# A change to a kernel

A Trainium2 kernel in Tile. Each change is traced through the code before it is run; then its result is given, and at the end why.

## The inputs

The reference program's inputs, by name, type and shape:

~~~text
x: float32 [128, 64, 256]
adj: float32 [64, 64]
L0_gnn_W1: float32 [512, 256]
L0_gnn_b1: float32 [512]
L0_gnn_g1: float32 [512]
L0_gnn_be1: float32 [512]
L0_gnn_W2: float32 [256, 512]
L0_gnn_b2: float32 [256]
L0_gnn_g2: float32 [256]
L0_gnn_be2: float32 [256]
L1_gnn_Wc: float32 [256, 256]
L1_gnn_bc: float32 [256]
L1_gnn_g1: float32 [256]
L1_gnn_be1: float32 [256]
L1_gnn_Wq: float32 [256, 256]
L1_gnn_Wk: float32 [256, 256]
L1_gnn_Wv: float32 [256, 256]
L1_gnn_Wo: float32 [256, 256]
L1_gnn_bo: float32 [256]
L1_gnn_g2: float32 [256]
L1_gnn_be2: float32 [256]
L1_gnn_W1: float32 [256, 512]
L1_gnn_b1: float32 [512]
L1_gnn_W2: float32 [512, 256]
L1_gnn_b2: float32 [256]
L1_gnn_g3: float32 [256]
L1_gnn_be3: float32 [256]
L2_gnn_Wg0: float32 [256, 256]
L2_gnn_bg0: float32 [256]
L2_gnn_Wg1: float32 [256, 256]
L2_gnn_bg1: float32 [256]
L2_gnn_Wih: float32 [4, 1024, 256]
L2_gnn_Whh: float32 [4, 1024, 256]
L2_gnn_bih: float32 [4, 1024]
L2_gnn_bhh: float32 [4, 1024]
L3_gnn_W: float32 [256, 256]
L3_gnn_a: float32 [512, 1]
~~~

## The kernel

This version passes the check below. Parts that the changes do not touch are left out, as marked.

~~~python
import heapq
from contextlib import ExitStack
import concourse.bass as bass
import concourse.tile as tile
from concourse import mybir
from concourse._compat import with_exitstack
from concourse.masks import make_identity
F32 = mybir.dt.float32
AF = mybir.ActivationFunctionType
ALU = mybir.AluOpType
AX = mybir.AxisListType
PSUM = bass.MemoryType.PSUM
P = 128
B, N, D = 128, 64, 256
NBLK = 16
TB = 512
NT = 4
HID = 512
MS = 4
BIG = 3.0e38
EIG_STEPS = 26
TEMPS = 8
NG = 4
BG = B // NG
EPS = 1e-5
LAG, LAG_T = 0.06, 0.2
MARGIN = {"T": 2.0, "V": 0.5, "S": 0.5}
@with_exitstack
def kernel_body(ctx: ExitStack, tc: tile.TileContext, a: dict, out: bass.AP):
    nc = tc.nc
    V, S, G, T = nc.vector, nc.scalar, nc.gpsimd, nc.tensor
    def bc_mid(ap, n):
        return ap.unsqueeze(1).to_broadcast([ap.shape[0], n, ap.shape[1]])
    def bc_last(ap, n):
        return ap.unsqueeze(2).to_broadcast([ap.shape[0], ap.shape[1], n])
    def tm(s):
        return s.rearrange("p (t d) -> p t d", t=NT)
    def fm(s):
        return s.rearrange("p (c k) -> p c k", c=2)
# ... lines 40 to 44 left out
    class Stock:
        def __init__(self, items):
            self.items, self.free, self.shut = [], [], {}
            self.add(items, 0.0)
        def add(self, items, t, part=None):
            for it in items:
                heapq.heappush(self.free, (t, len(self.items)))
                self.items.append((it, part))
        def take(self):
            return heapq.heappop(self.free)[1]
        def __getitem__(self, j):
            return self.items[j][0]
        def give(self, j, t=None):
            if Clock.task is not None and self is mem:
                Clock.task[5] -= 1
            heapq.heappush(self.free, (Clock.end if t is None else t, j))
        def close(self, part):
            self.shut[part] = sum(1 for _, p in self.items if p == part)
        def withdraw(self, spared):
            for f in sorted(self.free, reverse=True):
                part = self.items[f[1]][1]
                if part in self.shut and spared():
                    self.free.remove(f)
                    heapq.heapify(self.free)
                    self.shut[part] -= 1
    class Stream:
        def __init__(self, width, prio, tasks, urgent=False):
            self.width, self.prio, self.tasks, self.n = width, prio, tasks, 0
            self.urgent = urgent
    done = {}
    def mark(*key):
        done[key] = Clock.end
    def ready(*keys):
        if all(k in done for k in keys):
            return max([0.0] + [done[k] for k in keys])
        return None
    def step(e, us, ps=0, sl=0, waits=True, at=None, tbl=None):
        return (e, us, ps, sl, waits, at, tbl)
    def flow(streams, margin):
# ... lines 84 to 105 left out
            def safe(r, sl):
                left = len(mem.free) - sl
                for short, held, rank in lack:
                    if r is not None and rank == r[0]:
                        short, held = short - sl, held + sl
                    if short > left:
                        return False
                    left += held
                return True
# ... lines 115 to 148 left out
    cp = ctx.enter_context(tc.tile_pool(name="const", bufs=1))
    big = ctx.enter_context(tc.tile_pool(name="big", bufs=1))
    dram = ctx.enter_context(tc.tile_pool(name="dram", bufs=1, space=bass.MemoryType.DRAM))
    psp = ctx.enter_context(tc.tile_pool(name="ps", bufs=1, space=PSUM))
    sm = ctx.enter_context(tc.tile_pool(name="small", bufs=6))
    def ctile(shape, name, pool=cp):
        return pool.tile(shape, F32, tag=name, name=name)
    Xp = [ctile([P, 2, NT * D], f"x{i}", big) for i in range(NBLK // 2)]
    Xs = [Xp[i // 2][:, i % 2, :] for i in range(NBLK)]
    X = [tm(s) for s in Xs]
    Hg = [ctile([P, 4 * NT * D], f"h{g}", big) for g in range(NG)]
    Hs = [Hg[i // 4][:, (i % 4) * NT * D : (i % 4 + 1) * NT * D] for i in range(NBLK)]
    H = [fm(s) for s in Hs]
    hT = [t.rearrange("p (c n b) -> p c n b", c=2, n=N) for t in Hg]
    XD = [dram.tile([P, NT, D], F32, tag=f"xd{i}", name=f"xd{i}") for i in range(NBLK)]
    PS = Stock([ctile([P, NT * D], f"ps{j}", psp) for j in range(4)])
    mem = Stock([ctile([P, NT * D], f"t{j}", big) for j in range(TEMPS)])
    WA = ctile([P, 4, 2 * D], "wA", big)
    WB = ctile([P, 4, 2 * D], "wB", big)
# ... lines 168 to 170 left out
    wp = c0.enter_context(tc.tile_pool(name="w_l0", bufs=1))
    bdA = ctile([P, P], "bdA", wp)
    bdAT = ctile([P, P], "bdAT")
    adj2 = ctile([P, N], "adj2", wp)
    halves = slice(0, N), slice(N, P)
# ... lines 176 to 185 left out
    ident = ctile([P, P], "ident")
# ... lines 187 to 191 left out
    AhT = ctile([P, P], "AhT", wp)
    LnT = ctile([P, P], "LnT")
    def stats(y):
        n = y.shape[1]
        st = sm.tile([P, n, 6], F32, tag="ln_st", name="ln_st")
        mv = sm.tile([P, n, 2], F32, tag="ln_mv", name="ln_mv")
        rs = sm.tile([P, n], F32, tag="ln_rs", name="ln_rs")
        for t in range(n):
            V.bn_stats(st[:, t, :], y[:, t, :])
            V.bn_aggr(mv[:, t, :], st[:, t, :])
        V.tensor_scalar(rs, mv[:, :, 1], EPS, None, ALU.add)
        return mv, rs
    def ln_steps(y):
        yield step("V", 2.45)
        mv, rs = stats(y)
        yield step("G", 1.0)
        G.tensor_tensor(rs, rs, neghalf[:, :NT], ALU.pow)
        yield step("V", 1.9)
        for t in range(NT):
            V.tensor_scalar(
                y[:, t, :], y[:, t, :], mv[:, t, 0:1], rs[:, t : t + 1], ALU.subtract, ALU.mult
            )
    def ln_affine_steps(y, g, b):
        yield step("V", 2.45)
        mv, rs = stats(y)
        yield step("G", 1.0)
        G.tensor_tensor(rs, rs, neghalf[:, :NT], ALU.pow)
        yield step("V", 3.4)
        for t in range(NT):
            V.scalar_tensor_tensor(y[:, t, :], y[:, t, :], mv[:, t, 0:1], g, ALU.subtract, ALU.mult)
            o = b if len(b.shape) == 2 else b[:, t, :]
            dst = y if len(b.shape) == 2 else b
            V.scalar_tensor_tensor(dst[:, t, :], y[:, t, :], rs[:, t : t + 1], o, ALU.mult, ALU.add)
    def ln_steps_act(y):
        n = y.shape[1]
        yield step("V", 0.6 * n)
        mv, rs = stats(y)
        yield step("G", 1.0)
        G.tensor_tensor(rs, rs, neghalf[:, :n], ALU.pow)
        yield step("V", 0.2)
        nm = sm.tile([P, n], F32, tag="ln_nm", name="ln_nm")
        V.scalar_tensor_tensor(nm, mv[:, :, 0], -1.0, rs, ALU.mult, ALU.mult)
        yield step("S", 0.6 * n)
        for t in range(n):
            S.activation(
                y[:, t, :], y[:, t, :], AF.Identity, scale=rs[:, t : t + 1], bias=nm[:, t : t + 1]
            )
    def aggregate(ps, y, mT):
        for c in range(2):
            for t in range(NT):
                T.matmul(
                    ps[:, c, t * P : (t + 1) * P],
                    y[:, t, c * P : (c + 1) * P],
                    mT,
                    start=True,
                    stop=True,
                )
    def to_fm(ps, y):
        for c in range(2):
            for t in range(y.shape[1]):
                T.transpose(ps[:, c, t * P : (t + 1) * P], y[:, t, c * P : (c + 1) * P], ident)
    def to_tm(ps, yT):
        for t in range(ps.shape[1]):
            for c in range(2):
                T.transpose(ps[:, t, c * P : (c + 1) * P], yT[:, c, t * P : (t + 1) * P], ident)
    def mm_fm(ps, w, yT, nk, off=0):
        for c in range(2):
            for k in range(nk):
                T.matmul(
                    ps[:, c, :],
                    w[:, k, (off + c) * P : (off + c + 1) * P],
                    yT[:, k, :],
                    start=(k == 0),
                    stop=(k == nk - 1),
                )
    def mm_tm(ps, yT, w, nk):
        for t in range(NT):
            for k in range(nk):
                T.matmul(
                    ps[:, t, :],
                    yT[:, k, t * P : (t + 1) * P],
                    w[:, k, :],
                    start=(k == 0),
                    stop=(k == nk - 1),
                )
    def by_chunk(ap):
        return ap.rearrange("(k p) m -> p k m", p=P)
    def load_w(pool, name, ap, queue=nc.sync):
        k, m = ap.shape
        w = ctile([P, k // P, m], name, pool)
        queue.dma_start(w, by_chunk(ap))
        return w
    def load_rows(r, aps):
        for j, ap in enumerate(aps):
            nc.sync.dma_start(r[:, j, :], ap.partition_broadcast(P))
    def load_col(pool, name, ap):
        r = ctile(list(ap.shape), name, pool)
        nc.sync.dma_start(r, ap)
        return r
    bn = {}
    with c0:
        ep = c0.enter_context(tc.tile_pool(name="eig", bufs=2))
# ... lines 294 to 316 left out
        def pse(n):
            e_turn[0] ^= 1
            return e_ps[:, e_turn[0], :n]
        def etile(name, n=P, bufs=2):
            return ep.tile([P, n], F32, tag=name, name=name, bufs=bufs)
        Sy = etile("Sy", bufs=1)
        d3 = etile("d3", 2, 1)
        V.scalar_tensor_tensor(Sy, bdA, 1.0, bdAT, ALU.mult, ALU.add, accum_out=d3[:, 0:1])
        tmp = etile("etmp")
        V.scalar_tensor_tensor(tmp, bdA, 1.0, ident, ALU.mult, ALU.mult, accum_out=d3[:, 1:2])
# ... lines 327 to 334 left out
        T.matmul(pa, An, dg, start=True, stop=True)
        V.tensor_scalar(AhT, pa, dinv, None, ALU.mult)
        def eig():
# ... lines 338 to 353 left out
            M = etile("eM")
            V.scalar_tensor_tensor(M, ident, sh, Sy, ALU.mult, ALU.add)
            for _ in range(EIG_STEPS):
# ... lines 357 to 370 left out
                M = etile("eM")
# ... lines 372 to 387 left out
            t_ = etile("etmp")
            V.tensor_scalar(t_, bdAT, 2.0, r_, ALU.mult, ALU.mult)
            V.tensor_tensor(LnT, t_, ident, ALU.subtract)
        def bn_coeffs(name, nch, st, g, be):
            mv = ctile([P, nch, 2], f"{name}mv")
# ... lines 393 to 408 left out
        def first_block(i):
            if i >= len(early):
                yield step("Q", 6.0, sl=1)
                xs = mem.take()
                nc.sync.dma_start(tm(mem[xs]), x_blk[i])
            else:
                xs = early[i]
            yield step("T", 1.8, ps=1, sl=1)
            ps = PS.take()
            ag = mem.take()
            aggregate(fm(PS[ps]), tm(mem[xs]), AhT)
            mem.give(xs)
            yield step("V", 1.25, ps=-1)
            aggT = fm(mem[ag])
            V.tensor_copy(aggT, fm(PS[ps]))
            PS.give(ps)
            for hf in range(2):
                dst = fm(Xs[i]) if hf == 0 else H[i]
                yield step("T", 3.45, ps=1)
                ps = PS.take()
                mm_fm(fm(PS[ps]), W1T, aggT, 2, off=2 * hf)
                if hf:
                    mem.give(ag)
                yield step("S", 1.3, ps=-1, waits=hf == 1)
                for c in range(2):
                    f = 2 * hf + c
                    S.activation(dst[:, c, :], fm(PS[ps])[:, c, :], AF.Identity, bias=cols["b1"][:, f : f + 1])
                PS.give(ps)
                yield step("V", 1.25, waits=hf == 1)
# ... lines 438 to 440 left out
        def second_block(i):
            sc1, sh1 = bn["bn1"]
            src = [(fm(Xs[i]) if f < 2 else H[i])[:, f % 2, :] for f in range(4)]
            yield step("S", 2.8)
            for f in range(4):
                S.activation(src[f], src[f], AF.Relu, scale=sc1[:, f : f + 1], bias=sh1[:, f : f + 1])
            yield step("T", 6.9, ps=1)
            ps = PS.take()
# ... lines 449 to 484 left out
        flow([Stream(6, 0, tasks)], {"T": 2.0})
        PS.give(0)
        Wc, Wq, Wk, Wv = (WA[:, j, :].rearrange("p (k m) -> p k m", k=2) for j in range(4))
        W1 = WB[:, 0:2, :]
        W2 = WB[:, 2:4, :].rearrange("p j (k m) -> p (j k) m", k=2)
        for k, w in zip(("Wc", "Wq", "Wk", "Wv", "Wo", "W1", "W2"), (Wc, Wq, Wk, Wv, Wo, W1, W2)):
            nc.sync.dma_start(w, by_chunk(a[f"L1_gnn_{k}"]))
        names = ("bc", "g1", "be1", "bo", "g2", "b2", "g3", "be3")
        load_rows(rows, [a[f"L1_gnn_{k}"] for k in names])
        row = {k: bc_mid(rows[:, j, :], NT) for j, k in enumerate(names)}
        b1c = load_col(cp, "l1b1", a["L1_gnn_b1"])
        g2c = ctile([P, 2], "g2c")
        be2c = ctile([P, 2], "be2c")
        nc.sync.dma_start(g2c, a["L1_gnn_g2"].rearrange("(c p) -> p c", p=P))
        nc.sync.dma_start(be2c, a["L1_gnn_be2"].rearrange("(c p) -> p c", p=P))
        rb2 = rows[:, names.index("b2"), :]
        be2 = ctile([P, D], "be2", wp)
        nc.sync.dma_start(be2, a["L1_gnn_be2"].partition_broadcast(P))
        V.tensor_tensor(rb2, rb2, be2, ALU.add)
    sc2, sh2 = bn["bn2"]
    Wv_par = Wv.rearrange("p k (u r e) -> p k r u e", u=2, r=2)
    def end_block(i):
        x = X[i]
        yield step("Q", 6.0, sl=1)
        xin = mem.take()
        nc.sync.dma_start(tm(mem[xin]), x_blk[i])
        yield step("S", 1.4)
        for c in range(2):
            S.activation(
                H[i][:, c, :], H[i][:, c, :], AF.Identity, scale=sc2[:, c : c + 1], bias=sh2[:, c : c + 1]
            )
        yield step("T", 0.9, ps=1)
        ps = PS.take()
        to_tm(tm(PS[ps]), H[i])
        mark("h", i)
        yield step("V", 1.25, ps=-1)
        V.tensor_tensor(x, tm(PS[ps]), tm(mem[xin]), ALU.add)
        PS.give(ps)
        mem.give(xin)
        yield from ln_steps_act(x)
        mark("end", i)
    def block(i):
        x = X[i]
        mark("begun", i)
        yield step("T", 1.8, ps=1, sl=1)
        ps = PS.take()
        s_xp = mem.take()
        aggregate(fm(PS[ps]), x, LnT)
        yield step("S", 1.05, ps=-1)
        S.copy(mem[s_xp], PS[ps])
        PS.give(ps)
        yield step("T", 3.45, ps=1, sl=1)
        ps = PS.take()
        s_y = mem.take()
        mm_tm(tm(PS[ps]), fm(mem[s_xp]), Wc, 2)
        mem.give(s_xp)
        yield step("V", 1.25, ps=-1)
        y = tm(mem[s_y])
        V.tensor_tensor(y, tm(PS[ps]), row["bc"], ALU.add)
        PS.give(ps)
        yield from ln_affine_steps(y, rows[:, names.index("g1"), :], rows[:, names.index("be1"), :])
        yield step("V", 1.25)
        V.scalar_tensor_tensor(y, y, 0.0, x, ALU.max, ALU.add)
        yield step("T", 0.9, ps=1, sl=1)
        ps = PS.take()
        s_x1 = mem.take()
        to_fm(fm(PS[ps]), y)
        yield step("S", 1.05, ps=-1)
        x1T = fm(mem[s_x1])
        S.copy(mem[s_x1], PS[ps])
        PS.give(ps)
        qk = []
        for w in (Wq, Wk):
            yield step("T", 3.45, ps=1, sl=1)
            ps = PS.take()
            qk.append(mem.take())
            mm_fm(fm(PS[ps]), w, x1T, 2)
            yield step("S", 1.05, ps=-1, waits=False)
            if w is Wq:
                S.activation(mem[qk[-1]], PS[ps], AF.Copy, scale=0.125)
            else:
                S.copy(mem[qk[-1]], PS[ps])
            PS.give(ps)
        qT, kT = fm(mem[qk[0]]), fm(mem[qk[1]])
        yield step("T", 3.6, ps=1, sl=1)
        ps = PS.take()
        s_v = mem.take()
        pv = PS[ps].rearrange("p (b u e) -> p b u e", b=8, u=2)
        for b in range(8):
            for r in range(2):
                for k in range(2):
# ... lines 576 to 581 left out
                    )
        mem.give(s_x1)
        yield step("S", 1.05, ps=-1, waits=False)
        v = mem[s_v].rearrange("p (b u e) -> p b u e", b=8, u=2)
        S.copy(mem[s_v], PS[ps])
        PS.give(ps)
        yield step("G", 2.4, waits=False)
        G.tensor_tensor(y, y, row["bo"], ALU.add)
        yield step("T", 1.8, ps=1, sl=1)
        ps = PS.take()
        s_e = mem.take()
        pq = PS[ps].rearrange("p (r g m) -> p r g m", r=2, g=8)
        for b in range(8):
            t, s = b // 2, b % 2
            for u in range(2):
                for r in range(2):
                    T.matmul(
                        pq[s * N : (s + 1) * N, r, 2 * t + u, :],
                        qT[r * N : (r + 1) * N, u, b * N : (b + 1) * N],
                        kT[r * N : (r + 1) * N, u, b * N : (b + 1) * N],
                        start=True,
                        stop=True,
                    )
        for j in qk:
            mem.give(j)
        yield step("V", 1.4, ps=-1)
        e = mem[s_e].rearrange("p (g r m) -> p g r m", g=8, r=2)
        em = mem[s_e].rearrange("p (h m) -> p h m", h=16)
        for r in range(2):
            V.tensor_tensor(e[:, :, r, :], pq[:, r, :, :], bc_mid(cap1, 8), ALU.min)
        PS.give(ps)
        yield step("V", 2.5)
        mx = sm.tile([P, 16], F32, tag="mx", name="mx")
        V.reduce_max(mx, em, axis=AX.X)
# ... lines 616 to 618 left out
        yield step("V", 1.5)
        sums = sm.tile([P, 16], F32, tag="sums", name="sums")
        V.reduce_sum(sums, em, axis=AX.X)
        V.reciprocal(sums, sums)
        yield step("G", 1.9)
        G.tensor_tensor(em, em, bc_last(sums, N), ALU.mult)
        yield step("T", 0.9, ps=1, sl=1)
        ps = PS.take()
        s_a = mem.take()
        pt = PS[ps].rearrange("p (g m) -> p g m", g=8)
        for g in range(8):
            T.transpose(pt[:, g, :], e[:, g, :, :].rearrange("p r m -> p (r m)"), ident)
        mem.give(s_e)
        yield step("S", 1.05, ps=-1)
        aT = mem[s_a].rearrange("p (g m) -> p g m", g=8)
        S.copy(mem[s_a], PS[ps])
        PS.give(ps)
        yield step("T", 2.0, ps=1, sl=1)
        ps = PS.take()
        s_o = mem.take()
        po = fm(PS[ps])
        for b in range(8):
            t, s = b // 2, b % 2
            for u in range(2):
                for r in range(2):
                    T.matmul(
                        po[r * N : (r + 1) * N, u, b * N : (b + 1) * N],
                        v[r * N : (r + 1) * N, b, u, :],
                        aT[r * N : (r + 1) * N, 2 * t + u, s * N : (s + 1) * N],
                        start=True,
                        stop=True,
                    )
        mem.give(s_v)
        mem.give(s_a)
        yield step("S", 1.05, ps=-1)
        S.copy(mem[s_o], PS[ps])
        PS.give(ps)
        yield step("T", 3.45, ps=1)
        ps = PS.take()
        mm_tm(tm(PS[ps]), fm(mem[s_o]), Wo, 2)
        mem.give(s_o)
        yield step("V", 1.25, ps=-1)
        V.tensor_tensor(y, tm(PS[ps]), y, ALU.add)
        PS.give(ps)
        yield from ln_steps(y)
        yield step("T", 0.9, ps=1, sl=1)
        ps = PS.take()
        s_x2 = mem.take()
        to_fm(fm(PS[ps]), y)
        yield step("S", 1.4, ps=-1)
        x2T = fm(mem[s_x2])
        for c in range(2):
            S.activation(
                x2T[:, c, :], fm(PS[ps])[:, c, :], AF.Identity, scale=g2c[:, c : c + 1], bias=be2c[:, c : c + 1]
            )
        PS.give(ps)
        yield step("G", 4.7, waits=False)
        G.tensor_tensor(y, y, row["g2"], ALU.mult)
        G.tensor_tensor(y, y, row["b2"], ALU.add)
        gs = []
        for hf in range(2):
            yield step("T", 3.45, ps=1, sl=1)
            ps = PS.take()
            gs.append(mem.take())
            mm_fm(fm(PS[ps]), W1, x2T, 2, off=2 * hf)
            if hf:
                mem.give(s_x2)
            yield step("S", 1.4, ps=-1, waits=hf == 1, tbl="gelu")
            for c in range(2):
                f = 2 * hf + c
                S.activation(
                    fm(mem[gs[hf]])[:, c, :], fm(PS[ps])[:, c, :], AF.Gelu, bias=b1c[:, f : f + 1]
                )
            PS.give(ps)
# ... lines 693 to 695 left out
        ps = PS.take()
        for t in range(NT):
            for k in range(4):
                T.matmul(
                    tm(PS[ps])[:, t, :],
                    fm(mem[gs[k // 2]])[:, k % 2, t * P : (t + 1) * P],
                    W2[:, k, :],
# ... lines 703 to 714 left out
    gw = ctx.enter_context(tc.tile_pool(name="w_gcn", bufs=1))
    WL = {1: (ctile([P, 2, 4 * D], "wL", gw),)}
# ... lines 717 to 739 left out
        ps = PS.take()
# ... lines 741 to 750 left out
    def score_columns():
        yield step("Q", 4.0, sl=1)
        s = mem.take()
        WT = mem[s][:, : 2 * D].rearrange("p (k m) -> p k m", k=2)
        nc.sync.dma_start(WT, by_chunk(a["L3_gnn_WT"]))
        yield step("T", 1.5, ps=1)
        ps = PS.take()
# ... lines 758 to 773 left out
    def hT_block(i):
        return hT[i // 4][:, :, :, (i % 4) * 8 : (i % 4) * 8 + 8]
    def lstm(p, n, parts, x_of, out_of):
        us = n * 1.68e-3
        v_us, g_us, s_us = (0.05 + n * r for r in (1.25e-3, 2.3e-3, 1.15e-3))
        def bias(g, c):
            return bl[:, p - 1, 2 * g + c : 2 * g + c + 1]
        def of(sl):
            return mem[sl][:, : 2 * n].rearrange("p (c k) -> p c k", c=2)
        def spread(ap, q):
            m, shape = parts[q]
            ap = ap[..., m]
            if len(ap.shape) == 2:
                return ap.rearrange("p (w b) -> p w b", w=shape)
            return ap.rearrange("p c (w b) -> p c w b", w=shape)
        def products(pair, ps=1, sl=1):
# ... lines 790 to 804 left out
        def gates(pair, t, ps, sl):
            t = yield step("S", 0.1 + n * 2.5e-3, ps=-1, at=t, waits=False, tbl="sigmoid")
            for j, (g, c) in enumerate(pair):
                S.activation(of(sl)[:, j], fm(PS[ps])[:, j, :n], AF.Tanh if g == 2 else AF.Sigmoid, bias=bias(g, c))
            PS.give(ps)
            return t, sl
        def last_h(c, o, th):
            for q in range(len(parts)):
                out_of(q, c, spread(o, q), spread(th, q))
# ... lines 814 to 850 left out
        def product(g, name, y, dst, first=False):
            for k in range(2):
                T.matmul(
                    dst, WS[p][name](k, g), y[:, k], start=first and k == 0, stop=k == 1, skip_group_check=not first
                )
        def shaped(ap):
            d = " ".join("pc"[: len(ap.shape) - 1])
            return ap.rearrange(f"{d} (w b) -> {d} w b", w=parts[0][1])
# ... lines 859 to 874 left out
            def places(g):
                v = PS[tiles[g]].rearrange("p (j k) -> p j k", j=4)[:, :, :hn]
                return v, mem[act[g]][:, : 2 * n].rearrange("p (j k) -> p j k", j=4)
            def stage1(g):
                t = yield step("T", 2 * us, ps=1, sl=1, at=lambda: sums_at(p, t_1), waits=False)
                tiles[g], act[g] = PS.take(), mem.take()
                v, y = places(g)
                product(g, "A11", x_u, shaped(v[:, 0, :]), first=True)
                product(g, "S1", T1, v[:, 3, :], first=True)
                at[g, "a"] = yield step("S", copy_us, at=t - us, waits=False)
                S.copy(y[:, 0, :], v[:, 0, :])
                at[g, "e"] = yield step("S", copy_us, at=t, waits=False)
                S.copy(y[:, 3, :], v[:, 3, :])
            def differences():
                yield step("V", two_us, at=h_at, waits=False)
                V.tensor_tensor(T2, h_v, T1, ALU.subtract)
                t_h.append((yield step("V", two_us, at=h_at, waits=False)))
                V.tensor_tensor(shaped(T3), shaped(h_v), x_v, ALU.subtract)
                t_h.append((yield step("G", g_us, at=t_h[1], waits=False)))
                G.tensor_tensor(T4, h_u, T2, ALU.subtract)
            def stage2(g):
                v, y = places(g)
                yield step("T", us, at=h_at, waits=False)
                product(g, "A12", h_u, v[:, 2, :])
                yield step("T", us, at=max(h_at, at[g, "e"]), waits=False)
                product(g, "S4", h_v, v[:, 3, :])
                t = yield step("T", us, at=max(t_h[1], at[g, "a"]), waits=False)
                product(g, "S2", T2, v[:, 0, :])
                at[g] = yield step("V", half_us, at=t, waits=False)
                V.tensor_copy(y[:, 1, :], v[:, 0, :])
            def stage3(g):
                v, y = places(g)
                t = yield step("T", us, at=at[g], waits=False)
                product(g, "S3", T3, v[:, 0, :])
                at[g, "0"] = yield step("V", two_us, at=at[g], waits=False)
                V.tensor_tensor(y[:, 0:2, :], v[:, 2:4, :], y[:, 0:2, :], ALU.add)
                at[g] = yield step("V", half_us, at=t, waits=False)
                V.tensor_tensor(y[:, 3, :], v[:, 0, :], y[:, 3, :], ALU.add)
            def stage4(g):
                v, y = places(g)
                f = AF.Tanh if g == 2 else AF.Sigmoid
                t = yield step("T", us, at=max(t_h[2], at[g]), waits=False)
                product(g, "A22", T4, v[:, 0, :])
                yield step("S", 0.1 + n * 1.15e-3, at=at[g, "0"], waits=False, tbl="sigmoid")
                S.activation(of(act[g])[:, 0], of(act[g])[:, 0], f, bias=bias(g, 0))
                yield step("S", copy_us, at=at[g], waits=False, tbl="sigmoid")
                S.activation(y[:, 3, :], y[:, 3, :], f, bias=bias(g, 1))
                at[g] = yield step("S", copy_us, ps=-1, at=t, waits=False, tbl="sigmoid")
                S.activation(y[:, 2, :], v[:, 0, :], f, bias=bias(g, 1))
                PS.give(tiles[g])
# ... lines 925 to 963 left out
    def plain_steps(p, n, us, of, bias, x_of, shaped, last_h, s_cell, s_h, h_at):
        v_us, g_us, s_us = (0.05 + n * r for r in (1.25e-3, 2.3e-3, 1.15e-3))
        for s in range(1, p):
# ... lines 967 to 984 left out
            for c in range(2):
# ... lines 986 to 988 left out
                A, F = of(sa), of(sb)
# ... lines 990 to 1009 left out
            if not last:
                s_h = h_new
            h_at = t
        yield step("V", 0.0, at=h_at, waits=False)
        mem.give(s_cell)
    def gcn_block(i):
        yield step("T", 1.8, ps=1, sl=1)
        ps = PS.take()
        s_a = mem.take()
        aggregate(fm(PS[ps]), X[i], bdAT)
        yield step("Q", 4.0, waits=False)
        nc.sync.dma_start(XD[i], X[i])
        mem.add([Xs[i]], Clock.end, part=("x", i // 2) if i < 8 else None)
        mark("x", i)
        yield step("S", 1.05, ps=-1)
        S.copy(mem[s_a], PS[ps])
        PS.give(ps)
        yield step("T", 3.45, ps=1, sl=1)
        ps = PS.take()
        s_h1 = mem.take()
        mm_tm(tm(PS[ps]), fm(mem[s_a]), Wg0, 2)
        mem.give(s_a)
        yield step("V", 1.25, ps=-1)
        h1 = tm(mem[s_h1])
        V.tensor_tensor(h1, tm(PS[ps]), bc_mid(rb0, NT), ALU.add)
        PS.give(ps)
        yield step("S", 1.05)
        S.activation(mem[s_h1], mem[s_h1], AF.Relu)
        yield step("T", 1.8, ps=1, sl=1)
        ps = PS.take()
        s_a = mem.take()
        aggregate(fm(PS[ps]), h1, bdAT)
        mem.give(s_h1)
        yield step("S", 1.05, ps=-1)
        S.copy(mem[s_a], PS[ps])
        PS.give(ps)
        yield step("T", 3.45, ps=1, sl=1)
        ps = PS.take()
        s_h2 = mem.take()
        mm_fm(fm(PS[ps]), Wg1, fm(mem[s_a]), 2)
        mem.give(s_a)
        yield step("V", 1.4, ps=-1)
        h2 = fm(mem[s_h2])
        for c in range(2):
            V.tensor_tensor(
                h2[:, c, :].rearrange("p (b n) -> p b n", b=8),
                fm(PS[ps])[:, c, :].rearrange("p (b n) -> p b n", b=8),
                bc_mid(rb1[:, c, :], 8),
                ALU.add,
            )
        PS.give(ps)
        t = yield step("S", 1.05)
        S.activation(mem[s_h2], mem[s_h2], AF.Relu)
        def out_of(q, c, o, th):
            V.tensor_tensor(
                hT_block(i)[:, c, :, :].rearrange("p n b -> p b n"), o, th, ALU.mult
            )
        yield step("T", 0.0)
        h2 = h2.rearrange("p c (b n) -> p c b n", b=8)
        yield from lstm(1, TB, [(slice(0, TB), 8)], lambda s, q: h2, out_of)
        yield step("V", 0.0)
        mem.give(s_h2)
        mark("p", 1, i)
    def unit(p, g, w0, nw, b0, nb):
        src = hT[g][:, :, w0 * p : (w0 + nw) * p, b0 : b0 + nb].rearrange("p c (w q) b -> p c w q b", q=p)
        hn = nw * nb // 2
        even = nw % 2 == 0
        parts = [(slice(q * hn, (q + 1) * hn), nw // 2 if even else nw) for q in range(2)]
        if nb < BG:
            parts = [(slice(0, 2 * hn), nw)]
        def half(ap, q):
            if len(parts) == 1:
                return ap
            if even:
                return ap[..., q * nw // 2 : (q + 1) * nw // 2, :]
            return ap[..., q * nb // 2 : (q + 1) * nb // 2]
        def x_of(s, q):
            return half(src[:, :, :, s, :], q)
        def out_of(q, c, o, th):
            V.tensor_tensor(half(src[:, c, :, p - 1, :], q), o, th, ALU.mult)
        yield from lstm(p, nw * nb, parts, x_of, out_of)
        mark("p", p, g, w0, nw, b0, nb)
    def units_of(p, g):
        if p == 4:
            u = [(0, 16, 0, BG)] if g < NG - 1 else [(0, 16, b, BG // 2) for b in (0, BG // 2)]
        else:
            u = [(w, n, 0, BG) for w, n in {2: ((0, 16), (16, 16)), 3: ((0, 12), (12, 9))}[p]]
        return [("p", p, g) + k for k in u]
    WS = {}
    def load_lstm(p, ih, hh):
        WL[p] = ih, hh
        for w, k in ((ih, "Wih"), (hh, "Whh")):
            yield step("Q", 8.0)
            nc.sync.dma_start(w, by_chunk(a[f"L2_gnn_{k}"][p - 1]))
        mark("w", p)
# ... lines 1105 to 1110 left out
        def block(w, c):
            return lambda k, g: w[:, k, g, c, :]
        def whole(w):
            return lambda k, g: w[k][g]
        def gates(ms):
            return ms[0].rearrange("p (g m) -> p g m", m=P) if len(ms) == 1 else None
# ... lines 1117 to 1136 left out
    def sums_at(p, t):
        return None if ("ws", p) not in done else max(t, done[("ws", p)])
    def last_block(i, t0=0, nt=NT):
        yield step("Q", 4.0, sl=1)
        s_x = mem.take()
        x = tm(mem[s_x])[:, :nt, :]
        nc.sync.dma_start(x, XD[i][:, t0 : t0 + nt, :])
        r = nt / NT
        yield step("S", 2.2 * r, sl=1)
        s_h = mem.take()
        hb = fm(mem[s_h])[:, :, : nt * P]
        for c in range(2):
            S.copy(
                hb[:, c, :].rearrange("p (b n) -> p b n", n=N),
                hT_block(i)[:, c, :, 2 * t0 : 2 * (t0 + nt)].rearrange("p n b -> p b n"),
            )
        yield step("T", 0.9 * r, ps=1)
        ps = PS.take()
        px = tm(PS[ps])[:, :nt, :]
        to_tm(px, hb)
        mem.give(s_h)
        mark("read", i)
        yield step("V", 0.1 + 1.2 * r, ps=-1)
        V.tensor_tensor(x, px, x, ALU.add)
        PS.give(ps)
        yield from ln_steps_act(x)
        yield step("T", 0.9 * r, ps=1, sl=1)
        ps = PS.take()
        s_xT = mem.take()
        px = fm(PS[ps])[:, :, : nt * P]
        to_fm(px, x)
        yield step("S", 0.3 + 1.1 * r, ps=-1)
        xT = fm(mem[s_xT])[:, :, : nt * P]
        pairs, into = (ap.rearrange("p c (u e k) -> p c u e k", e=2, k=P) for ap in (px, xT))
        S.copy(into[:, :, :, 0], pairs[:, :, :, 0])
        for h in range(2):
            S.copy(into[:, :, :, 1, halves[1 - h]], pairs[:, :, :, 1, halves[h]])
        PS.give(ps)
        s12 = sm.tile([P, NT, 2], F32, tag="s12", name="s12")
        for t in range(0, nt, 2):
            end = t == nt - 2
            yield step("T", 1.75, ps=1, sl=int(t == 0))
            ps = PS.take()
            pw = fm(PS[ps])
            if t == 0:
                s_w = mem.take()
                Wh = tm(mem[s_w])
            for j in range(2):
                for k in range(2):
                    T.matmul(
                        pw[:, j, : D + 2],
                        xT[:, k, (t + j) * P : (t + j + 1) * P],
                        Wx[:, k, :],
                        start=(k == 0),
                        stop=(k == 1),
                    )
            if end:
                mem.give(s_xT)
            yield step("V", 0.2, waits=end)
            V.tensor_copy(s12[:, t : t + 2, :], pw[:, :, D : D + 2])
            yield step("S", 0.7, ps=-1, waits=False)
            S.copy(Wh[:, t : t + 2, :], pw[:, :, :D])
            PS.give(ps)
        yield step("G", 0.1 + 0.5 * r, sl=1)
        s_e = mem.take()
        e, aT, d = (mem[s_e][:, j * nt * N : (j + 1) * nt * N].rearrange("p (t m) -> p t m", t=nt) for j in range(3))
        G.tensor_tensor(d, bc_mid(unit2, nt), bc_last(s12[:, :nt, 1], N), ALU.mult)
        yield step("T", 0.1 + 0.9 * r, ps=1)
        ps = PS.take()
        pe = PS[ps][:, : nt * N].rearrange("p (t m) -> p t m", t=nt)
        T.matmul(pe, bdones, d, start=True, stop=False)
        T.matmul(pe, ident, bc_last(s12[:, :nt, 0], N), start=False, stop=True)
        yield step("V", 0.3 + 1.2 * r, ps=-1)
        mx = sm.tile([P, NT], F32, tag="mx3", name="mx3")
# ... lines 1211 to 1216 left out
        sums = sm.tile([P, NT], F32, tag="sums3", name="sums3")
# ... lines 1218 to 1223 left out
        ps = PS.take()
        pt = PS[ps][:, : nt * N].rearrange("p (t m) -> p t m", t=nt)
# ... lines 1226 to 1232 left out
        ps = PS.take()
        po = PS[ps].rearrange("p (e u d) -> p e u d", e=2, u=2)
# ... lines 1235 to 1263 left out
    def lend(g):
        mem.add([Hs[i] for i in range(4 * g, 4 * g + 4)], Clock.end, part=("h", g))
    def call(f, *args):
        f(*args)
    def all_of(p):
        return ready(*[k for g in range(NG) for k in units_of(p, g)])
    def closed(g):
        return g < 2 or mem.shut.get(("h", g)) == 0
# ... lines 1272 to 1311 left out
    def pieces(*ws, n=2 * D):
        ws = [w.rearrange("p j m -> p (j m)") for w in ws]
        return [[w[:, j : j + n]] for w in ws for j in range(0, w.shape[1], n)]
    def tiles(j):
        return Xp[j]
    def wide(w):
        return w.rearrange("p (k j) m -> p k (j m)", k=2)
# ... lines 1319 to 1326 left out
    def units_at_end(i):
        b = i % 4 * 8
        return [u for u in units_of(4, i // 4) if u[-2] <= b < u[-2] + u[-1]]
    def last_of(i, *part):
        return (lambda: ready(("wx",), *units_at_end(i)), lambda: last_block(i, *part), 3)
    early = NBLK - NBLK // NG
# ... lines 1333 to 1348 left out
_OUT = ((B, N, D), "float32")
# ... lines 1350 to 1366 left out
def kernel(**inputs):
# ... lines 1368 to 1374 left out
    for name, v in _layout(inputs).items():
        arrays[f"in_{name}_dram"] = v
        args[name] = nc.dram_tensor(
            f"in_{name}_dram", v.shape, _mybir.dt.from_np(v.dtype), kind="ExternalInput"
        ).ap()
    shape, dtype = _OUT
    out = nc.dram_tensor("out_0_dram", shape, _mybir.dt.from_np(_np.dtype(dtype)), kind="ExternalOutput").ap()
# ... lines 1382 to 1386 left out
~~~

## The check

Each version is built for the chip and then run in the instruction-level simulator with its race detector on. The run must end, and the outputs must be finite and agree with the reference within bounds. A version can fail by a data race, a semaphore race, a deadlock, NaN or inf, wrong values, a read of memory that it has not written, or a refusal by the build. The simulator fills memory that was never written with NaN and refuses most reads of bytes that still belong to an earlier tile. Tile gives a tile its slot at its first write; tiles of one tag take their slots in the order in which the code first writes them, while other ready work may be reordered; a deadlock over slots is found when the kernel is built. The race detector takes semaphore waits and drains, with what follows from them, as order. Queue order serves between TensorE's matmuls and transposes, except in the row-tile case below; on another engine it does not order a compute instruction's write after an earlier compute instruction's read, whatever the distance. It also counts as data races, when nothing orders them, two engines on one PSUM bank and 32-partition quadrant, reads included; two matmuls from different row tiles of one tiling mode into one bank and quadrant; and two Pool instructions in which different Q7 cores both read or both write the same 16 partitions, the cores being counted from each operand's start partition. A wait on an engine's compute instruction covers its earlier compute instructions. Most reads of SBUF or PSUM bytes last written under another tensor's name are refused, padding included.

## Change 1, to the kernel above

~~~diff
--- before.py
+++ after.py
@@ -236,24 +236,38 @@
             S.activation(
                 y[:, t, :], y[:, t, :], AF.Identity, scale=rs[:, t : t + 1], bias=nm[:, t : t + 1]
             )
+    def part(ps, s, g):
+        return ps[:, s * TB + g * N : s * TB + (g + 1) * N]
+    def joined(ps, n=2 * NT):
+        return ps.rearrange("p (s g e) -> p g s e", s=2, e=N)[:, :n]
+    def runs(ap):
+        if len(ap.shape) == 2:
+            return ap.rearrange("p (g s e) -> p g s e", s=2, e=N)
+        return ap.rearrange("p t (c s e) -> p (t c) s e", s=2, e=N)
     def aggregate(ps, y, mT):
         for c in range(2):
             for t in range(NT):
-                T.matmul(
-                    ps[:, c, t * P : (t + 1) * P],
-                    y[:, t, c * P : (c + 1) * P],
-                    mT,
-                    start=True,
-                    stop=True,
-                )
-    def to_fm(ps, y):
+                for s, h in enumerate(halves):
+                    T.matmul(
+                        part(ps, s, c * NT + t),
+                        y[h, t, c * P : (c + 1) * P],
+                        mT[h, h],
+                        start=True,
+                        stop=True,
+                    )
+    def to_fm(ps, y, turn=False):
+        n = y.shape[1]
         for c in range(2):
-            for t in range(y.shape[1]):
-                T.transpose(ps[:, c, t * P : (t + 1) * P], y[:, t, c * P : (c + 1) * P], ident)
+            for t in range(n):
+                for s, h in enumerate(halves):
+                    T.transpose(
+                        part(ps, s ^ (t % 2) if turn else s, c * n + t), y[h, t, c * P : (c + 1) * P], ident[h, h]
+                    )
     def to_tm(ps, yT):
-        for t in range(ps.shape[1]):
+        for t in range(yT.shape[2] // P):
             for c in range(2):
-                T.transpose(ps[:, t, c * P : (c + 1) * P], yT[:, c, t * P : (t + 1) * P], ident)
+                for s, h in enumerate(halves):
+                    T.transpose(part(ps, s, 2 * t + c), yT[h, c, t * P : (t + 1) * P], ident[h, h])
     def mm_fm(ps, w, yT, nk, off=0):
         for c in range(2):
             for k in range(nk):
@@ -413,14 +427,14 @@
                 nc.sync.dma_start(tm(mem[xs]), x_blk[i])
             else:
                 xs = early[i]
-            yield step("T", 1.8, ps=1, sl=1)
+            yield step("T", 0.95, ps=1, sl=1)
             ps = PS.take()
             ag = mem.take()
-            aggregate(fm(PS[ps]), tm(mem[xs]), AhT)
+            aggregate(PS[ps], tm(mem[xs]), AhT)
             mem.give(xs)
             yield step("V", 1.25, ps=-1)
             aggT = fm(mem[ag])
-            V.tensor_copy(aggT, fm(PS[ps]))
+            V.tensor_copy(runs(mem[ag]), joined(PS[ps]))
             PS.give(ps)
             for hf in range(2):
                 dst = fm(Xs[i]) if hf == 0 else H[i]
@@ -488,7 +502,12 @@
         W1 = WB[:, 0:2, :]
         W2 = WB[:, 2:4, :].rearrange("p j (k m) -> p (j k) m", k=2)
         for k, w in zip(("Wc", "Wq", "Wk", "Wv", "Wo", "W1", "W2"), (Wc, Wq, Wk, Wv, Wo, W1, W2)):
-            nc.sync.dma_start(w, by_chunk(a[f"L1_gnn_{k}"]))
+            src = by_chunk(a[f"L1_gnn_{k}"])
+            if k in ("Wq", "Wk", "Wv"):
+                for m, j in ((slice(0, P), slice(0, P)), (slice(P, P + N), slice(P + N, 2 * P)), (slice(P + N, 2 * P), slice(P, P + N))):
+                    nc.sync.dma_start(w[:, :, m], src[:, :, j])
+            else:
+                nc.sync.dma_start(w, src)
         names = ("bc", "g1", "be1", "bo", "g2", "b2", "g3", "be3")
         load_rows(rows, [a[f"L1_gnn_{k}"] for k in names])
         row = {k: bc_mid(rows[:, j, :], NT) for j, k in enumerate(names)}
@@ -513,12 +532,12 @@
             S.activation(
                 H[i][:, c, :], H[i][:, c, :], AF.Identity, scale=sc2[:, c : c + 1], bias=sh2[:, c : c + 1]
             )
-        yield step("T", 0.9, ps=1)
-        ps = PS.take()
-        to_tm(tm(PS[ps]), H[i])
+        yield step("T", 0.5, ps=1)
+        ps = PS.take()
+        to_tm(PS[ps], H[i])
         mark("h", i)
         yield step("V", 1.25, ps=-1)
-        V.tensor_tensor(x, tm(PS[ps]), tm(mem[xin]), ALU.add)
+        V.tensor_tensor(runs(x), joined(PS[ps]), runs(mem[xin]), ALU.add)
         PS.give(ps)
         mem.give(xin)
         yield from ln_steps_act(x)
@@ -526,12 +545,12 @@
     def block(i):
         x = X[i]
         mark("begun", i)
-        yield step("T", 1.8, ps=1, sl=1)
+        yield step("T", 0.95, ps=1, sl=1)
         ps = PS.take()
         s_xp = mem.take()
-        aggregate(fm(PS[ps]), x, LnT)
+        aggregate(PS[ps], x, LnT)
         yield step("S", 1.05, ps=-1)
-        S.copy(mem[s_xp], PS[ps])
+        S.copy(runs(mem[s_xp]), joined(PS[ps]))
         PS.give(ps)
         yield step("T", 3.45, ps=1, sl=1)
         ps = PS.take()
@@ -545,13 +564,13 @@
         yield from ln_affine_steps(y, rows[:, names.index("g1"), :], rows[:, names.index("be1"), :])
         yield step("V", 1.25)
         V.scalar_tensor_tensor(y, y, 0.0, x, ALU.max, ALU.add)
-        yield step("T", 0.9, ps=1, sl=1)
+        yield step("T", 0.5, ps=1, sl=1)
         ps = PS.take()
         s_x1 = mem.take()
-        to_fm(fm(PS[ps]), y)
+        to_fm(PS[ps], y)
         yield step("S", 1.05, ps=-1)
         x1T = fm(mem[s_x1])
-        S.copy(mem[s_x1], PS[ps])
+        S.copy(runs(mem[s_x1]), joined(PS[ps]))
         PS.give(ps)
         qk = []
         for w in (Wq, Wk):
@@ -591,17 +610,18 @@
         ps = PS.take()
         s_e = mem.take()
         pq = PS[ps].rearrange("p (r g m) -> p r g m", r=2, g=8)
-        for b in range(8):
-            t, s = b // 2, b % 2
+        for t in range(NT):
             for u in range(2):
-                for r in range(2):
-                    T.matmul(
-                        pq[s * N : (s + 1) * N, r, 2 * t + u, :],
-                        qT[r * N : (r + 1) * N, u, b * N : (b + 1) * N],
-                        kT[r * N : (r + 1) * N, u, b * N : (b + 1) * N],
-                        start=True,
-                        stop=True,
-                    )
+                for s in range(2):
+                    b = 2 * t + s
+                    for r in range(2):
+                        T.matmul(
+                            pq[s * N : (s + 1) * N, r, 2 * t + u, :],
+                            qT[r * N : (r + 1) * N, u, b * N : (b + 1) * N],
+                            kT[r * N : (r + 1) * N, u, b * N : (b + 1) * N],
+                            start=True,
+                            stop=True,
+                        )
         for j in qk:
             mem.give(j)
         yield step("V", 1.4, ps=-1)
@@ -622,18 +642,18 @@
         V.reciprocal(sums, sums)
         yield step("G", 1.9)
         G.tensor_tensor(em, em, bc_last(sums, N), ALU.mult)
-        yield step("T", 0.9, ps=1, sl=1)
+        yield step("T", 0.5, ps=1, sl=1)
         ps = PS.take()
         s_a = mem.take()
-        pt = PS[ps].rearrange("p (g m) -> p g m", g=8)
         for g in range(8):
-            T.transpose(pt[:, g, :], e[:, g, :, :].rearrange("p r m -> p (r m)"), ident)
+            for s, h in enumerate(halves):
+                T.transpose(part(PS[ps], s, g), mem[s_e][h, g * P : (g + 1) * P], ident[h, h])
         mem.give(s_e)
         yield step("S", 1.05, ps=-1)
         aT = mem[s_a].rearrange("p (g m) -> p g m", g=8)
-        S.copy(mem[s_a], PS[ps])
-        PS.give(ps)
-        yield step("T", 2.0, ps=1, sl=1)
+        S.copy(runs(mem[s_a]), joined(PS[ps]))
+        PS.give(ps)
+        yield step("T", 1.3, ps=1, sl=1)
         ps = PS.take()
         s_o = mem.take()
         po = fm(PS[ps])
@@ -642,9 +662,9 @@
             for u in range(2):
                 for r in range(2):
                     T.matmul(
-                        po[r * N : (r + 1) * N, u, b * N : (b + 1) * N],
-                        v[r * N : (r + 1) * N, b, u, :],
-                        aT[r * N : (r + 1) * N, 2 * t + u, s * N : (s + 1) * N],
+                        po[halves[r ^ u], u, b * N : (b + 1) * N],
+                        v[halves[r], b, u, :],
+                        aT[halves[r], 2 * t + u, s * N : (s + 1) * N],
                         start=True,
                         stop=True,
                     )
@@ -661,15 +681,19 @@
         V.tensor_tensor(y, tm(PS[ps]), y, ALU.add)
         PS.give(ps)
         yield from ln_steps(y)
-        yield step("T", 0.9, ps=1, sl=1)
+        yield step("T", 0.5, ps=1, sl=1)
         ps = PS.take()
         s_x2 = mem.take()
-        to_fm(fm(PS[ps]), y)
+        to_fm(PS[ps], y)
         yield step("S", 1.4, ps=-1)
         x2T = fm(mem[s_x2])
         for c in range(2):
             S.activation(
-                x2T[:, c, :], fm(PS[ps])[:, c, :], AF.Identity, scale=g2c[:, c : c + 1], bias=be2c[:, c : c + 1]
+                runs(mem[s_x2])[:, c * NT : (c + 1) * NT],
+                joined(PS[ps])[:, c * NT : (c + 1) * NT],
+                AF.Identity,
+                scale=g2c[:, c : c + 1],
+                bias=be2c[:, c : c + 1],
             )
         PS.give(ps)
         yield step("G", 4.7, waits=False)
@@ -1013,16 +1037,16 @@
         yield step("V", 0.0, at=h_at, waits=False)
         mem.give(s_cell)
     def gcn_block(i):
-        yield step("T", 1.8, ps=1, sl=1)
+        yield step("T", 0.95, ps=1, sl=1)
         ps = PS.take()
         s_a = mem.take()
-        aggregate(fm(PS[ps]), X[i], bdAT)
+        aggregate(PS[ps], X[i], bdAT)
         yield step("Q", 4.0, waits=False)
         nc.sync.dma_start(XD[i], X[i])
         mem.add([Xs[i]], Clock.end, part=("x", i // 2) if i < 8 else None)
         mark("x", i)
         yield step("S", 1.05, ps=-1)
-        S.copy(mem[s_a], PS[ps])
+        S.copy(runs(mem[s_a]), joined(PS[ps]))
         PS.give(ps)
         yield step("T", 3.45, ps=1, sl=1)
         ps = PS.take()
@@ -1035,13 +1059,13 @@
         PS.give(ps)
         yield step("S", 1.05)
         S.activation(mem[s_h1], mem[s_h1], AF.Relu)
-        yield step("T", 1.8, ps=1, sl=1)
+        yield step("T", 0.95, ps=1, sl=1)
         ps = PS.take()
         s_a = mem.take()
-        aggregate(fm(PS[ps]), h1, bdAT)
+        aggregate(PS[ps], h1, bdAT)
         mem.give(s_h1)
         yield step("S", 1.05, ps=-1)
-        S.copy(mem[s_a], PS[ps])
+        S.copy(runs(mem[s_a]), joined(PS[ps]))
         PS.give(ps)
         yield step("T", 3.45, ps=1, sl=1)
         ps = PS.take()
@@ -1150,27 +1174,23 @@
                 hb[:, c, :].rearrange("p (b n) -> p b n", n=N),
                 hT_block(i)[:, c, :, 2 * t0 : 2 * (t0 + nt)].rearrange("p n b -> p b n"),
             )
-        yield step("T", 0.9 * r, ps=1)
-        ps = PS.take()
-        px = tm(PS[ps])[:, :nt, :]
-        to_tm(px, hb)
+        yield step("T", 0.5 * r, ps=1)
+        ps = PS.take()
+        to_tm(PS[ps], hb)
         mem.give(s_h)
         mark("read", i)
         yield step("V", 0.1 + 1.2 * r, ps=-1)
-        V.tensor_tensor(x, px, x, ALU.add)
+        V.tensor_tensor(runs(x), joined(PS[ps], 2 * nt), runs(x), ALU.add)
         PS.give(ps)
         yield from ln_steps_act(x)
-        yield step("T", 0.9 * r, ps=1, sl=1)
+        yield step("T", 0.5 * r, ps=1, sl=1)
         ps = PS.take()
         s_xT = mem.take()
-        px = fm(PS[ps])[:, :, : nt * P]
-        to_fm(px, x)
-        yield step("S", 0.3 + 1.1 * r, ps=-1)
-        xT = fm(mem[s_xT])[:, :, : nt * P]
-        pairs, into = (ap.rearrange("p c (u e k) -> p c u e k", e=2, k=P) for ap in (px, xT))
-        S.copy(into[:, :, :, 0], pairs[:, :, :, 0])
-        for h in range(2):
-            S.copy(into[:, :, :, 1, halves[1 - h]], pairs[:, :, :, 1, halves[h]])
+        to_fm(PS[ps], x, turn=True)
+        yield step("S", 0.1 + 0.95 * r, ps=-1)
+        xT = mem[s_xT][:, : 2 * nt * P]
+        S.copy(runs(xT), joined(PS[ps], 2 * nt))
+        xT = xT.rearrange("p (c k) -> p c k", c=2)
         PS.give(ps)
         s12 = sm.tile([P, NT, 2], F32, tag="s12", name="s12")
         for t in range(0, nt, 2):
~~~

### Trace

1. Hunks in order.
- New `part`, `joined`, `runs`; `aggregate`, `to_fm`, `to_tm` split into K=64 halves. Half s writes columns `s*512 + g*64` of a PS tile [128,1024] fp32, which is 2 banks.
- `first_block`: new `aggregate` call, evacuation through `runs`/`joined`.
- Weight load: Wq, Wk, Wv take three DMAs each, columns 128:192 and 192:256 swapped.
- `end_block`: `to_tm`, add with `runs(x)`, `runs(mem[xin])`.
- `block`: aggregate, `to_fm`, copies.
- `pq` loop order becomes t, u, s, r.
- Transposes of `e` split into halves.
- `po` output partitions become `halves[r ^ u]`.
- `x2T` activation through 4-D views.
- `gcn_block`: two aggregates.
- `last_block`: `to_tm`, `to_fm(turn=True)`, one copy instead of three, `xT` packed.
- Step costs change throughout. No tags, pools or semaphores are added.

2. Views. `part(ps,s,g)`: g=0,s=0 gives 0:64; g=3,s=1 gives 704:768; g=7,s=1 gives 960:1024. Half 0 lies in the first bank, half 1 in the second. `joined[p,g,s,e]` is column s*512+g*64+e, the same map. `runs` on a 2-D tile is column g*128+s*64+e. On `x` [P,4,256] it has g=2t+c; the merge `(t c)` is contiguous, with t stride 256 = 2×128. Each PSUM operand spans 1024 elements with dim 0 as partitions, and each VectorE instruction has one PSUM input.

3. `aggregate` values. Old: out[f, t*128+j] = Σ_k y[k,t,f]·mT[k,j] over 128 rows. New: k and j both within h. Is mT block-diagonal? The lines filling `bdA` and `bdAT`, and those building `An` and `dg` for `AhT`, are left out. The printed `LnT = t_ - ident` with `t_ = 2·bdAT·r_` keeps the pattern of `bdAT`; `adj2` is [P,N], and attention treats partition half s as batch 2t+s, so the two halves are separate graphs. With g = c*4+t the SBUF column is c*512+t*128+s*64+e, the old `fm` layout. Both operands start at partition 0 or both at 64; the output covers 128 partitions from 0.

4. `to_fm`/`to_tm` values. Input `y[h,t,128 cols]` is [64,128], identity `ident[h,h]` is [64,64] at the same partitions, output [128,64]. `to_fm`, n=4: g=c*4+t, token s*64+e of tile t, as before. `to_tm`: input partitions are features c*128+s*64.., output partitions are tokens, g=2t+c, landing at `x[:,t,c*128+s*64+e]`. Correct feature. `end_block` and `block` read all 8 groups, all written.

5. Do the split instructions conflict in a bank? The Trainium skill, "PSUM — Partial Sum Buffer", states that TensorE writes from different row tiles of one tiling mode into one bank and quadrant at the same time collide. In `aggregate`, `to_fm`, `to_tm` and the `e` transposes, row tile 0 (s=0) writes only bank 0 of the tile and row tile 64 only bank 1, since `part` adds `s * TB`. With turn=False this is closed by that offset. On reuse of a PS tile, the evacuating engine's read waits on the earlier matmuls and the next writes wait on that read.

6. `pq` reorder. Row tile is r (operands at `r*N`), bank is r (`r=2, g=8` gives r*512). The order of s and u changes nothing in that pairing. All 32 outputs are written with start=True.

7. `e` transposes. `mem[s_e][h, g*128:(g+1)*128]` is (r,m) for queries of half s; output [(r m), 64] goes to `aT[:, g, s*64+e]`, which is what `aT[halves[r], 2t+u, s*N:(s+1)*N]` reads.

8. Weight swap and heads. Old q/k: chunk u, half r is head 2u+r. After the swap: (u=0,r)→head r; (u=1,r=0)→head 3; (u=1,r=1)→head 2. Wq and Wk swap alike. `Wv_par[k,r,u,e]` is column u*128+r*64+e, so (r=0,u=1) is head 3, consistent, if the left-out v matmul uses it as before. `po[halves[r^u], u]`: (u=1,r=0) head 3 goes to partitions 64:128 of chunk 1, features 192:256; (u=1,r=1) head 2 goes to 128:192. Wo is unswapped and matches. The three DMAs cover 0:128, 128:192, 192:256 disjointly, with 256-byte runs on the sync queue.

9. `po` banks. Bank is u. Before, row tile r wrote quadrants of half r only, so the row tiles never shared a quadrant. Now bank 0: r=0→quadrants 0-1, r=1→quadrants 2-3. Bank 1: r=0→quadrants 2-3, r=1→quadrants 0-1. Each bank and quadrant still has a single row tile, for every b. The output start partition gives the column tile, 0 or 64, both legal positions.

10. `x2T`. `joined[:, c*4:(c+1)*4]` is chunk c; scale and bias columns follow c. Both activations are on ScalarE, so sharing banks involves one engine.

11. `last_block` values. `to_tm`: `hb.shape[2]//P = nt`, groups 0..2nt-1, read by `joined(PS[ps], 2*nt)`. `to_fm(turn=True)`: half s of odd t lands in slot 1-s, reproducing the removed `halves[1-h]` swap. `xT` packed as c*nt*128+t*128, from g=c*nt+t. The removed copies wrote `mem[s_xT]`; the single new copy carries the same dependencies.

12. Do the turned transposes share a bank across row tiles? `part(ps, s ^ (t % 2) if turn else s, c * n + t)` with input `y[h, ...]`. Run for nt=4, c=0:
- t=0,s=0: row tile 0, bank 0, columns 0:64.
- t=0,s=1: row tile 64, bank 1, columns 512:576.
- t=1,s=0: row tile 0, bank 1, columns 576:640.
- t=1,s=1: row tile 64, bank 0, columns 64:128.
- Last, c=1,t=3,s=1: row tile 64, bank 0, columns 448:512.
Every output spans 128 partitions, so all four quadrants. The second and third instructions are adjacent on TensorE, from row tiles 64 and 0 of the same 64×128 tiling mode, both into bank 1. The first and fourth meet likewise in bank 0. The Trainium skill, "TensorE: Matmul & The Clock Gate", describes a transpose as a MATMUL with transpose mode on, so the rule of step 5 applies. What orders them? Tile gives two TensorE instructions queue order only, and the check denies queue order across row tiles. No other engine's instruction lies between them: all wait on the `ln_steps_act(x)` writes, and a wait on ScalarE's write of `x[:,1,:]` does not follow from completion of the t=0 transposes. Disjoint columns do not help, as the conflict is per bank and quadrant. Odd t exists whenever nt≥2, which the loop `range(0, nt, 2)` with `t + j` requires. The conflict arises in every `last_block`.

13. Remaining places. `gcn_block` aggregates follow steps 3 and 5; the DMA of `X[i]` is untouched. Lower step costs alter only the emission order by `flow` (partly left out); the `ps` and `sl` counts per step are unchanged. No space grows.

14. Weighing. Values trace correctly through steps 2-4 and 7-11, resting on block-diagonal matrices whose construction is partly left out. The earlier split instructions keep one row tile per bank and quadrant. A build refusal of the half transposes or 4-D views is possible but is supported by no printed line. The fault of step 12 is certain on every schedule and comes late, in the first `last_block`. The forecast is a data race: two TensorE writes from different row tiles into one PSUM bank in `to_fm(PS[ps], x, turn=True)`.

Verdict before the run: it fails with a data race (chance of passing: 12 in 100).

### Result

The version failed with a data race.

~~~text
PsumBankConflict: PSUM bank conflict (core 0): PE WRITE(ps2_99) and the earlier PE WRITE(ps2_99) both use PSUM bank 5, partitions 0-31, and nothing orders them: the earlier instruction is PE instruction #6760 and engine PE is only synchronized with PE instructions through #6756. PSUM collision: two Tensor Engine matmuls from different row tiles (stationary operands at SBUF partitions 64 and 0, tiling mode 64x128) write the same PSUM bank quadrant (partitions 0-127 and 0-127) without ordering. The PE array runs different row tiles of one tiling mode concurrently; on trn2 this is NRT error 1004 (PSUM_COLLISION) at 4 or more fp32 columns per matmul and silently wrong sums at 1-2 columns.
Prior Instruction I-11246 :  PE Matmult out=[dt.float32@ps2_99_set+512:[[1024, 128], [1, 64]]] in=[dt.float32@ident_131_set+8256:[[128, 64], [1, 64]], dt.float32@x5_74_set+131072:[[2048, 64], [1, 128]]] start_tensor_calc=True stop_tensor_calc=True is_transpose=True tile_size=(64, 128) tile_position=(64, 0) 
Current Instruction I-11247 :  PE Matmult out=[dt.float32@ps2_99_set+576:[[1024, 128], [1, 64]]] in=[dt.float32@ident_131_set:[[128, 64], [1, 64]], dt.float32@x5_74_set+256:[[2048, 64], [1, 128]]] start_tensor_calc=True stop_tensor_calc=True is_transpose=True tile_size=(64, 128) tile_position=(0, 0) 
~~~

## Trying a fix

Step 12 found this: I-11246 (row 64, `+512`) and I-11247 (row 0, `+576`) both write PSUM bank 5, from `to_fm(PS[ps], x, turn=True)`. A repair must keep half s in bank s and swap odd tiles at evacuation; no other printed call passes `turn`.

~~~diff
--- before.py
+++ after.py
@@ -256,5 +256,5 @@
                         stop=True,
                     )
-    def to_fm(ps, y, turn=False):
+    def to_fm(ps, y):
         n = y.shape[1]
         for c in range(2):
@@ -262,5 +262,5 @@
                 for s, h in enumerate(halves):
                     T.transpose(
-                        part(ps, s ^ (t % 2) if turn else s, c * n + t), y[h, t, c * P : (c + 1) * P], ident[h, h]
+                        part(ps, s, c * n + t), y[h, t, c * P : (c + 1) * P], ident[h, h]
                     )
     def to_tm(ps, yT):
@@ -1187,8 +1187,11 @@
         ps = PS.take()
         s_xT = mem.take()
-        to_fm(PS[ps], x, turn=True)
+        to_fm(PS[ps], x)
         yield step("S", 0.1 + 0.95 * r, ps=-1)
         xT = mem[s_xT][:, : 2 * nt * P]
-        S.copy(runs(xT), joined(PS[ps], 2 * nt))
+        into, pairs = (ap.rearrange("p (u o) s e -> p u o s e", o=2) for ap in (runs(xT), joined(PS[ps], 2 * nt)))
+        S.copy(into[:, :, 0], pairs[:, :, 0])
+        for s in range(2):
+            S.copy(into[:, :, 1, 1 - s], pairs[:, :, 1, s])
         xT = xT.rearrange("p (c k) -> p c k", c=2)
         PS.give(ps)
~~~

Every row tile of `to_fm` now has its own bank. Both values of `nt` are even, so odd g means odd t, and three ScalarE copies fill all of `xT` with the same swapped layout. Operands keep at most four dimensions, and no slot or step count changes. The risks are the split views and a fault in the left-out tail of `last_block` that the race hid; both look small, so a pass is likely. Chance of passing: 87 in 100.

The patched version passed the check.

The run confirms the patched version; it was not run on a chip. The patch cures the fault: half s stays in bank s. The try's "must" is too strong: a repair that orders the two row tiles' writes to a shared bank, by more than queue order, would also meet the rule. It gives up the single evacuation copy, back to three, while `yield step("S", 0.1 + 0.95 * r, ps=-1)` keeps its one-copy estimate. "Both values of `nt`" leans on left-out calls; printed is only the default `NT`, and `range(0, nt, 2)` with `t + j` needs an even `nt`.

## Why change 1 failed

The Trainium skill, "PSUM — Partial Sum Buffer", and the check agree: different row tiles of one tiling mode may not write one bank and quadrant at once, and software must order them; queue order does not serve. Before the change, each transpose took all 128 rows, one row tile, and ScalarE copies swapped the halves. By that page a chip would be harmed too, with error 1004 at 64 columns per matmul (not run on a chip).

The trace in hindsight. The forecast was right, and step 12 decided it. Step 1 is too broad in "Half s writes columns `s*512 + g*64`": with `turn=True` an odd tile's half s writes from column `(1-s)*512 + g*64`, as steps 11 and 12 trace. Step 8 is false in "with 256-byte runs": the first DMA moves 128 fp32 columns, 512-byte runs; only the two 64-column DMAs have 256. Step 2 is false in "Each PSUM operand spans 1024 elements": the `x2T` activations read 512 each through `joined`, and each half transpose writes 64 columns; nothing in the verdict rests on it. Step 3 rested on left-out lines for the block-diagonal matrices, step 8 on the left-out v matmul. The patched version keeps both and passed the check, so the simulator settles those doubts, and the build refusal weighed in step 14 did not occur. The bank 0 pair of step 12 has the same cause, goes with the repair, and was not reported.

To carry over. When a change splits matmuls or transposes into 64-row halves, list the row tile, bank and quadrants of each output, and check that no bank and quadrant is written by two row tiles of one tiling mode with only queue order between them. An index such as `s ^ (t % 2)` on the output column puts two row tiles in one bank, which is a conflict when the two are of one tiling mode, only queue order lies between them and their outputs share a quadrant, as outputs over all 128 partitions do.
